# A change to a kernel

A Trainium2 kernel in Tile for eight cores. Each change is traced through the code before it is run; then its result is given, and at the end why.

## The inputs

The reference program's inputs, by name, type and shape, before any split over the cores:

~~~text
L0_attn_x: bfloat16 [8, 512, 128]
L0_ffn_gate_weight: bfloat16 [64, 128]
L0_ffn_e_bias: bfloat16 [64]
L0_ffn_w1: bfloat16 [64, 64, 128]
L0_ffn_w2: bfloat16 [64, 128, 64]
L0_ffn_w3: bfloat16 [64, 64, 128]
L0_ffn_shared_gate: bfloat16 [128, 128]
L0_ffn_shared_up: bfloat16 [128, 128]
L0_ffn_shared_down: bfloat16 [128, 128]
~~~

## The kernel

This version passes the check below.

~~~python
import ml_dtypes
import numpy as np
import concourse.bass as bass
from concourse import mybir
BF = mybir.dt.bfloat16
FP16 = mybir.dt.float16
F32 = mybir.dt.float32
ACT = mybir.ActivationFunctionType
ALU = mybir.AluOpType
AX = mybir.AxisListType
GROUPS = [list(range(8))]
def input_shard_spec():
    a = ("core_a", "core_b", "hbm")
    return {
        "L0_attn_x": (a, None, None),
        "L0_ffn_w1": (a, None, None),
        "L0_ffn_w2": (a, None, None),
        "L0_ffn_w3": (a, None, None),
    }
def kernel(tc, ins, outs):
    nc = tc.nc
    x, gate, ebias = ins["L0_attn_x"], ins["L0_ffn_gate_weight"], ins["L0_ffn_e_bias"]
    w1, w2, w3 = ins["L0_ffn_w1"], ins["L0_ffn_w2"], ins["L0_ffn_w3"]
    sg, su, sd = ins["L0_ffn_shared_gate"], ins["L0_ffn_shared_up"], ins["L0_ffn_shared_down"]
    out = outs[0]
    bf = ml_dtypes.bfloat16
    ident = np.eye(128, dtype=np.float32)
    c = np.arange(896)[None, :]
    ustep = (c - 384 >= np.arange(128)[:, None]).astype(np.float32)
    cb_np = np.concatenate([ustep, np.repeat(np.eye(128)[:, :64], 64, axis=1)], axis=1).astype(bf)
    p = np.arange(128)
    tiny = np.broadcast_to(-(np.arange(64) + 1) * 1e-20, (128, 64)).astype(np.float32)
    hmask = (p[:, None] // 8 == np.arange(16)[None, :]).astype(np.float32)
    ca_np = np.concatenate([ident.astype(bf), hmask.view(bf)], axis=1)
    cf_np = np.concatenate([tiny, ident], axis=1).astype(np.float32)
    lt_np = (np.arange(8)[None, :] < np.arange(8)[:, None]).astype(np.float32)
    ca_d = nc.inline_tensor(ca_np, name="ca_tab")
    cb_d = nc.inline_tensor(cb_np, name="cb_tab")
    cf_d = nc.inline_tensor(cf_np, name="cf_tab")
    lt_d = nc.inline_tensor(lt_np, name="lt_tab")
    wk_d = nc.dram_tensor("wk_dram", [64, 512], BF)
    from contextlib import ExitStack
    BANK = 2048
    NPE = 0
    with ExitStack() as es:
        cp = es.enter_context(tc.sbuf_pool(name="const", bufs=1))
        wp = es.enter_context(tc.sbuf_pool(name="work", bufs=2))
        pp = es.enter_context(tc.psum_pool(name="pp", bufs=1))
        def ptile(shape, dt, tag, bank, bufs=1):
            return pp.tile(shape, dt, name=tag, tag=tag, offset=bank * BANK, bufs=bufs)
        def rt(shape, dt=F32):
            return ptile(shape, dt, "rt", 7)
        nmh = cp.tile([128, 1], F32, name="nmh")
        nc.gpsimd.memset(nmh[:], -0.5)
        zero = cp.tile([128, 512], BF, name="zero")
        nc.vector.memset(zero[:], 0.0)
        def warm(n, width=512):
            pz = ptile([128, 512], F32, "po", 6)
            for _ in range(n):
                nc.tensor.matmul(pz[:, 0:width], zero[:, 0:128], zero[:, 0:width], start=True, stop=True)
        mean_w = cp.tile([128, 1], BF, name="mean_w")
        nc.gpsimd.memset(mean_w[:], 1.0 / 512)
        warm(5)
        ca = cp.tile([128, 160], BF, name="ca")
        nc.scalar.dma_start(out=ca[:], in_=ca_d[:, :])
        x_sb = cp.tile([128, 4, 128], BF, name="x_sb")
        nc.sync.dma_start(out=x_sb[:], in_=x[0].rearrange("(k p) d -> p k d", p=128))
        cf = cp.tile([128, 192], F32, name="cf")
        nc.sync.dma_start(out=cf[:], in_=cf_d[:, :])
        idb = ca[:, 0:128]
        hm = ca[:, 128:160].bitcast(F32)
        tiny_t, idf = cf[:, 0:64], cf[:, 64:192]
        graw = cp.tile([64, 128], BF, name="graw")
        nc.sync.dma_start(out=graw[:], in_=gate[:, :])
        w13raw = cp.tile([128, 2, 4, 128], BF, name="w13raw")
        w2raw = cp.tile([128, 8, 64], BF, name="w2raw")
        nc.sync.dma_start(out=w13raw[:, 0], in_=w1.rearrange("e f h -> (e f) h").rearrange("(q p) h -> p q h", p=128))
        nc.sync.dma_start(out=w13raw[:, 1], in_=w3.rearrange("e f h -> (e f) h").rearrange("(q p) h -> p q h", p=128))
        nc.sync.dma_start(out=w2raw[:], in_=w2.rearrange("e h f -> h e f"))
        eb_b = cp.tile([128, 64], BF, name="eb_b")
        nc.sync.dma_start(out=eb_b[:], in_=ebias[:].unsqueeze(0).broadcast_to([128, 64]))
        sraw = cp.tile([128, 3, 128], BF, name="sraw")
        nc.sync.dma_start(out=sraw[:, 0], in_=sg[:, :])
        nc.sync.dma_start(out=sraw[:, 1], in_=su[:, :])
        nc.sync.dma_start(out=sraw[:, 2], in_=sd[:, :])
        cb = cp.tile([128, 896], BF, name="cb")
        nc.sync.dma_start(out=cb[:], in_=cb_d[:, 0:896])
        ust = cb[:, 0:896]
        sel = cp.tile([64, 4096], BF, name="sel")
        nc.sync.dma_start(out=sel[:], in_=cb_d[0:64, 896:4992])
        pid = nc.sync.partition_id()
        lt = cp.tile([64, 8], F32, name="lt")
        nc.sync.dma_start(out=lt[:], in_=lt_d[bass.ds(pid, 1), :].broadcast_to([64, 8]))
        xT = cp.tile([128, 512], BF, name="xT")
        pts2 = [ptile([128, 256], BF, "tt", 4, 2) for _ in range(2)]
        for k in range(4):
            nc.tensor.transpose(pts2[k // 2][:, (k % 2) * 128 : (k % 2 + 1) * 128], x_sb[:, k], idb)
        pmu = rt([128, 1])
        for k in range(4):
            nc.tensor.matmul(pmu[:], x_sb[:, k], mean_w[:], start=(k == 0), stop=(k == 3))
        nc.vector.tensor_copy(xT[:, 0:256], pts2[0][:])
        nc.scalar.copy(xT[:, 256:512], pts2[1][:])
        xm = cp.tile([128, 4, 16, 128], BF, name="xm")
        def mask(eng, s, h):
            eng.tensor_scalar(xm[:, s, h], xT[:, s * 128 : (s + 1) * 128], hm[:, h : h + 1], None, ALU.mult)
        for h in range(2):
            mask(nc.vector, 0, h)
        warm(2)
        musum = cp.tile([128, 1], F32, name="musum")
        muf = cp.tile([128, 16], F32, name="muf")
        mub = cp.tile([128, 2, 16], BF, name="mub")
        nc.vector.tensor_copy(musum[:], pmu[:])
        nc.vector.tensor_scalar(muf[:], hm, musum[:], None, ALU.mult)
        nc.vector.tensor_copy(mub[:, 0], muf[:])
        nc.vector.tensor_tensor(mub[:, 1], muf[:], mub[:, 0], ALU.subtract)
        for h in range(2, 4):
            mask(nc.vector, 0, h)
        V = cp.tile([128, 64, 9], FP16, name="V")
        ck = cp.tile([128, 64], F32, name="ck")
        PE = {mybir.EngineType.PE}
        def prep_values():
            pkey = rt([128, 4, 16])
            for k in range(4):
                for c in range(2):
                    nc.tensor.matmul(pkey[:, k], xT[:, k * 128 : (k + 1) * 128], mub[:, c], start=(c == 0), stop=(c == 1))
            nc.scalar.activation(ck[:], pkey[:].rearrange("p k h -> p (k h)"), ACT.Exp, scale=-1.0)
            nc.vector.tensor_copy(V[:, :, 8], ck[:])
            nc.vector.tensor_tensor(
                V[:, :, 0:8],
                x_sb[:].rearrange("p k (h d) -> p (k h) d", d=8),
                ck[:].unsqueeze(2).broadcast_to([128, 64, 8]),
                ALU.mult,
            )
        wmine = cp.tile([128, 3, 512], BF, name="wmine")
        wall = cp.tile([128, 8, 3, 512], BF, name="wall")
        sT = cp.tile([128, 3, 128], BF, name="sT")
        gT = cp.tile([128, 64], F32, name="gT")
        ebp = cp.tile([128, 64], F32, name="ebp")
        def prep_weights():
            for m in range(3):
                ptw = rt([128, 512], BF)
                for q in range(4):
                    src = w13raw[:, m, q] if m < 2 else w2raw[:].rearrange("p e f -> p (e f)")[:, q * 128 : (q + 1) * 128]
                    nc.tensor.transpose(ptw[:, q * 128 : (q + 1) * 128], src, idb)
                    if q == 1:
                        yield
                nc.vector.tensor_copy(wmine[:, m], ptw[:])
                yield
            pts = rt([128, 512], BF)
            for m in range(3):
                nc.tensor.transpose(pts[:, m * 128 : (m + 1) * 128], sraw[:, m], idb)
            nc.tensor.transpose(pts[:, 384:448], graw[:], idb[0:64, 0:64])
            yield
            nc.vector.tensor_copy(sT[:], pts[:, 0:384].rearrange("p (a b) -> p a b", a=3))
            nc.vector.tensor_copy(gT[:], pts[:, 384:448])
            nc.vector.tensor_scalar(ebp[:], eb_b[:], 0.5, None, ALU.add)
            yield
            with tc.collective(replica_groups=GROUPS, shared_outs=[wall[:]], sems=1) as cc:
                (recv,) = cc.sems
                cc.remote_dma_broadcast_einops(
                    wall[:].rearrange("p r m f -> p r (m f)"),
                    wmine[:].rearrange("p m f -> p (m f)"),
                    remote_sem=recv,
                    repeat="R p f -> S p R f",
                )
                yield
                cc.wait_inc(recv, 16, acquire=[wall[:]])
            yield
        x1 = cp.tile([128, 4, 128], F32, name="x1")
        x1T = cp.tile([128, 512], BF, name="x1T")
        Msel = cp.tile([128, 4, 64], BF, name="Msel")
        wTs = cp.tile([64, 512], F32, name="wTs")
        estash = cp.tile([128, 6, 16, 128], BF, name="estash")
        stash_ix = {(1, 0): 0, (2, 0): 1, (3, 0): 2, (2, 1): 3, (3, 1): 4, (3, 2): 5}
        def ln_stats(src):
            st = wp.tile([128, 6], F32, name="st")
            nc.vector.bn_stats(st[:], src)
            mv = wp.tile([128, 2], F32, name="mv", bufs=3)
            nc.vector.bn_aggr(mv[:], st[:])
            ve = wp.tile([128, 1], F32, name="ve")
            rs = wp.tile([128, 1], F32, name="rs", bufs=3)
            nc.gpsimd.tensor_scalar(ve[:], mv[:, 1:2], 1.0, 1e-5, ALU.mult, ALU.add)
            nc.gpsimd.tensor_tensor(rs[:], ve[:], nmh[:], ALU.pow)
            return mv, rs
        def layernorm(dst, src):
            mv, rs = ln_stats(src)
            nc.vector.tensor_scalar(dst, src, mv[:, 0:1], rs[:], ALU.subtract, ALU.mult)
        units = [(s_, h0, nh) for s_, nh in ((0, 2), (1, 2), (2, 4), (3, 8)) for h0 in range(0, 16, nh)]
        def scores(s, h0, nh):
            nk = 4 - s
            w = nh * 128
            ps = ptile([128, 1024], F32, "S", 0, 2)
            for jj in range(nk):
                for c in range(0, w, 512):
                    c1 = min(w, c + 512)
                    nc.tensor.matmul(
                        ps[:, jj * w + c : jj * w + c1],
                        xT[:, (s + jj) * 128 : (s + jj + 1) * 128],
                        xm[:, s, h0 : h0 + nh].rearrange("p h t -> p (h t)")[:, c:c1],
                        start=True,
                        stop=True,
                    )
            es_t = wp.tile([128, 1024], BF, name="es_t", bufs=5)
            nc.scalar.activation(es_t[:, 0 : nk * w], ps[:, 0 : nk * w], ACT.Exp)
            return es_t
        def keep_transposed(s, h0, nh, es_t):
            nk = 4 - s
            if nk == 1:
                return
            ptt = ptile([128, nk - 1, nh, 128], BF, "tt", 4, 2)
            for jj in range(1, nk):
                for i in range(nh):
                    nc.tensor.transpose(ptt[:, jj - 1, i], es_t[:, (jj * nh + i) * 128 : (jj * nh + i + 1) * 128], idb)
            i0 = stash_ix[(s + 1, s)]
            nc.vector.tensor_copy(estash[:, i0 : i0 + nk - 1, h0 : h0 + nh], ptt[:])
        def pv(s, h0, nh, es_t, po):
            for i in range(nh):
                h = h0 + i
                for j in range(4):
                    lhs = (
                        es_t[:, ((j - s) * nh + i) * 128 : ((j - s) * nh + i + 1) * 128]
                        if j >= s
                        else estash[:, stash_ix[(s, j)], h]
                    )
                    nc.tensor.matmul(po[:, h], lhs, V[:, j * 16 + h], start=(j == 0), stop=(j == 3))
        def route(s, po):
            rc = wp.tile([128, 16], F32, name="rc")
            nc.vector.reciprocal(rc[:], po[:, :, 8])
            att = wp.tile([128, 128], F32, name="att")
            nc.vector.tensor_tensor(
                att[:].rearrange("p (h d) -> p h d", d=8),
                po[:, :, 0:8],
                rc[:].unsqueeze(2).broadcast_to([128, 16, 8]),
                ALU.mult,
            )
            yield 0
            ys = wp.tile([128, 128], F32, name="ys", bufs=3)
            nc.vector.tensor_tensor(ys[:], att[:], x_sb[:, s], ALU.add)
            mv, rs = ln_stats(ys[:])
            yield 1
            nc.vector.tensor_scalar(x1[:, s], ys[:], mv[:, 0:1], rs[:], ALU.subtract, ALU.mult)
            yield 2
            p1 = ptile([128, 128], F32, "po", 6) if s == 3 else rt([128, 128])
            nc.tensor.transpose(p1[:], x1[:, s], idf)
            yield 3
            x1Tf = wp.tile([128, 128], F32, name="x1Tf")
            if s >= 2:
                nc.scalar.copy(x1Tf[:], p1[:])
                nc.scalar.copy(x1T[:, s * 128 : (s + 1) * 128], p1[:])
            else:
                nc.vector.tensor_copy(x1Tf[:], p1[:])
                nc.gpsimd.tensor_copy(x1T[:, s * 128 : (s + 1) * 128], x1Tf[:])
            yield 4
            pl = rt([128, 64])
            nc.tensor.matmul(pl[:], x1Tf[:], gT[:], start=True, stop=True)
            th = wp.tile([128, 64], F32, name="th", bufs=3)
            nc.scalar.activation(th[:], pl[:], ACT.Tanh, scale=0.5)
            sc = wp.tile([128, 64], F32, name="sc", bufs=3)
            nc.gpsimd.tensor_scalar(sc[:], th[:], 0.5, 0.5, ALU.mult, ALU.add)
            yield 5
            sfc = wp.tile([128, 64], F32, name="sfc")
            nc.vector.scalar_tensor_tensor(sfc[:], th[:], 0.5, ebp[:], ALU.mult, ALU.add)
            m8 = wp.tile([128, 8, 8], F32, name="m8")
            for gidx in range(8):
                nc.vector.max(m8[:, gidx], sfc[:, gidx * 8 : (gidx + 1) * 8])
            gs = wp.tile([128, 8], F32, name="gs")
            nc.vector.tensor_tensor(gs[:], m8[:, :, 0], m8[:, :, 1], ALU.add)
            gm = wp.tile([128, 8], F32, name="gm")
            nc.vector.max(gm[:], gs[:])
            yield 6
            tmp = wp.tile([128, 64], F32, name="tmp", bufs=3)
            nc.vector.scalar_tensor_tensor(
                tmp[:].rearrange("p (a b) -> p a b", b=8),
                gs[:].unsqueeze(2).broadcast_to([128, 8, 8]),
                gm[:, 3:4],
                sfc[:].rearrange("p (a b) -> p a b", b=8),
                ALU.is_ge,
                ALU.mult,
            )
            nc.vector.tensor_tensor(tmp[:], tmp[:], tiny_t, ALU.add)
            t8 = wp.tile([128, 8], F32, name="t8", bufs=3)
            nc.vector.max(t8[:], tmp[:])
            nc.vector.tensor_scalar(Msel[:, s], tmp[:], t8[:, 7:8], None, ALU.is_ge)
            yield 7
            wu = wp.tile([128, 64], F32, name="wu", bufs=3)
            den = wp.tile([128, 1], F32, name="den")
            nc.vector.scalar_tensor_tensor(wu[:], tmp[:], t8[:, 7:8], sc[:], ALU.is_ge, ALU.mult, accum_out=den[:])
            nc.vector.tensor_scalar(den[:], den[:], 1e-20, 0.4, ALU.add, ALU.mult)
            nc.vector.reciprocal(den[:], den[:])
            (nc.gpsimd if s == 0 else nc.vector).tensor_scalar(wu[:], wu[:], den[:], None, ALU.mult)
            yield 8
            pw = rt([64, 128])
            nc.tensor.transpose(pw[:], wu[:], idf)
            yield 9
            nc.scalar.copy(wTs[:, s * 128 : (s + 1) * 128], pw[:])
            yield 10
        prs = cp.tile([128, 17, 2, 512], BF, name="prs")
        def wtile(j, m):
            return sT[:, m] if j == 32 else wall[:, j // 4, m, (j % 4) * 128 : (j % 4 + 1) * 128]
        def ffn_in(q, t, pool):
            n = (t * 16 + q) % 3
            pgu = ptile([128, 2, 2, 256], F32, "S", 0, 2) if n < 2 else ptile([128, 2, 2, 256], F32, "X", 4)
            tok = slice(256 * t, 256 * t + 256)
            k = 2 if q < 16 else 1
            for m in range(2):
                for i in range(k):
                    nc.tensor.matmul(pgu[:, m, i], wtile(2 * q + i, m), x1T[:, tok], start=True, stop=True)
            sl = wp.tile([128, 2, 256], BF, name="sl", bufs=4)
            nc.scalar.activation(sl[:, 0:k], pgu[:, 0, 0:k], ACT.Silu)
            if q < 16 and pool:
                ub = wp.tile([128, 2, 256], BF, name="ub", bufs=3)
                nc.scalar.copy(ub[:], pgu[:, 1])
                nc.gpsimd.tensor_tensor(prs[:, q, :, tok], ub[:], sl[:], ALU.mult)
            else:
                nc.vector.tensor_tensor(prs[:, q, 0:k, tok], pgu[:, 1, 0:k], sl[:, 0:k], ALU.mult)
        pws = prep_weights()
        R = {}
        plan = {8: [0], 10: [0], 11: [0], 12: [0], 13: [0], 14: [0], 15: [0], 16: [1], 17: [1, 0], 18: [1], 19: [1, 1], 20: [1, 2], 21: [1, 2]}
        mixed = {mybir.EngineType.PE, mybir.EngineType.Activation, mybir.EngineType.DVE, mybir.EngineType.Pool}
        with tc.manual_schedule(engines=mixed):
            ets = {0: scores(*units[0])}
            prep_values()
            ets[1] = scores(*units[1])
            warm(2)
            po = {}
            for n in range(len(units) + 1):
                if n < 6:
                    for h in range(2 * n + 4, 2 * n + 6):
                        mask(nc.vector, 0, h)
                if n < 12:
                    for h in range(4 * n, 4 * n + 4):
                        mask(nc.gpsimd, 1 + h // 16, h % 16)
                if n + 2 < len(units):
                    ets[n + 2] = scores(*units[n + 2])
                if n < 1:
                    warm(1)
                if n < len(units):
                    keep_transposed(*units[n], ets[n])
                if n > 0:
                    u = units[n - 1]
                    if u[1] == 0:
                        po[u[0]] = ptile([128, 16, 9], F32, "po", 6)
                    pv(*u, ets.pop(n - 1), po[u[0]])
                    if n == len(units) or units[n][0] != u[0]:
                        R[u[0]] = route(u[0], po[u[0]])
                        next(R[u[0]])
                for b in plan.get(n, []):
                    next(R[b])
                if 2 <= n < 11 or n == 21:
                    next(pws)
            nxt = iter([(q, t) for t in range(2) for q in range(17)])
            def ffn(k=1, pool=None):
                for _ in range(k):
                    ffn_in(*next(nxt), pool)
            next(R[2])
            next(R[3])
            next(R[2])
            next(R[2])
            ffn(1, True)
            next(R[2])
            next(R[3])
            next(R[3])
            ffn(1, True)
            next(R[2])
            next(R[3])
            next(R[3])
            ffn(2, True)
            next(R[3])
            next(R[3])
            ffn(1, True)
            pc = ptile([64, 512], F32, "pc", 6)
            for s in range(4):
                nc.tensor.matmul(pc[:], Msel[:, s], ust[:, 384 - 128 * s : 896 - 128 * s], start=(s == 0), stop=(s == 3))
            cmine = cp.tile([64, 1], F32, name="cmine")
            nc.vector.tensor_copy(cmine[:], pc[:, 511:512])
            call = cp.tile([64, 8, 1], F32, name="call")
            with tc.collective(replica_groups=GROUPS, shared_outs=[call[:]], sems=1) as cc:
                (recv,) = cc.sems
                cc.remote_dma_broadcast_einops(call[:], cmine[:], remote_sem=recv, repeat="R p f -> S p R f")
                next(R[1])
                next(R[2])
                next(R[3])
                ffn(1, False)
                for b in range(4):
                    next(R[b])
                    next(R[b])
                ffn(1, False)
                cc.wait_inc(recv, 16, acquire=[call[:]])
            ffn(1, False)
        cl = cp.tile([64, 8], F32, name="cl")
        nc.vector.tensor_tensor(cl[:], call[:].rearrange("p r f -> p (r f)"), lt[:], ALU.mult)
        thr = cp.tile([64, 1], F32, name="thr")
        nc.vector.reduce_sum(thr[:], cl[:], axis=AX.X)
        nc.vector.tensor_scalar(thr[:], thr[:], -1.0, 128.5, ALU.mult, ALU.add)
        wk = cp.tile([64, 512], BF, name="wk")
        nc.vector.scalar_tensor_tensor(wk[:], pc[:], thr[:], wTs[:], ALU.is_le, ALU.mult)
        nc.sync.dma_start(out=wk_d[:, :], in_=wk[:])
        wbc = cp.tile([128, 32, 512], BF, name="wbc")
        for t in range(2):
            for q in range(NPE // 2, 16, 5):
                q1 = min(16, q + 5)
                for h in range(2):
                    nc.sync.dma_start(
                        out=wbc[64 * h : 64 * h + 64, 2 * q : 2 * q1, 256 * t : 256 * t + 256],
                        in_=wk_d[4 * q : 4 * q1, 256 * t : 256 * t + 256]
                        .rearrange("(j e) t -> e j t", e=2)[h]
                        .unsqueeze(0)
                        .broadcast_to([64, 2 * (q1 - q), 256]),
                    )
        for q, t in nxt:
            ffn_in(q, t, q % 4 == 1)
        for q in range(NPE // 2):
            pb_ = ptile([128, 2, 512], F32, "S", 0, 2)
            for i in range(2):
                j = 2 * q + i
                nc.tensor.matmul(pb_[:, i], sel[:, j * 128 : (j + 1) * 128], wk[:], start=True, stop=True)
            nc.scalar.copy(wbc[:, 2 * q : 2 * q + 2], pb_[:])
        fin = cp.tile([128, 4, 128], BF, name="fin")
        every = cp.tile([128, 8, 2, 256], BF, name="every")
        for t in range(2):
            pacc = ptile([128, 2, 128], F32, "pacc", 6, 2)
            nc.tensor.matmul(pacc[:].rearrange("p a b -> p (a b)"), zero[:, 0:128], zero[:, 0:256], start=True, stop=False, skip_group_check=True)
            for q in [16] + list(range(16)):
                if q < 16:
                    pw_ = wp.tile([128, 2, 256], BF, name="pwt", bufs=4)
                    eng = nc.gpsimd if q % 4 == 3 else nc.vector
                    eng.tensor_tensor(
                        pw_[:], prs[:, q, :, 256 * t : 256 * t + 256], wbc[:, 2 * q : 2 * q + 2, 256 * t : 256 * t + 256], ALU.mult
                    )
                for i in range(2 if q < 16 else 1):
                    for s in range(2):
                        lhs = pw_[:, i, s * 128 : (s + 1) * 128] if q < 16 else prs[:, 16, 0, 256 * t + s * 128 : 256 * t + (s + 1) * 128]
                        nc.tensor.matmul(pacc[:, s], lhs, wtile(2 * q + i, 2), start=False, stop=(q == 15 and i == 1), skip_group_check=True)
            for s in range(2):
                y2 = wp.tile([128, 128], F32, name="y2")
                nc.vector.tensor_tensor(y2[:], pacc[:, s], x1[:, 2 * t + s], ALU.add)
                layernorm(fin[:, 2 * t + s], y2[:])
            with tc.collective(replica_groups=GROUPS, shared_outs=[every[:, :, t]], sems=1) as cc:
                (recv,) = cc.sems
                cc.remote_dma_broadcast_einops(
                    every[:, :, t],
                    fin[:, 2 * t : 2 * t + 2].rearrange("p a b -> p (a b)"),
                    remote_sem=recv,
                    repeat="R p f -> S p R f",
                )
                cc.wait_inc(recv, 16, acquire=[every[:, :, t]])
            for s in range(2):
                (nc.sync if s == 0 else nc.scalar).dma_start(
                    out=out.rearrange("r (k p) d -> k p r d", p=128)[2 * t + s],
                    in_=every[:, :, t, s * 128 : (s + 1) * 128],
                )
~~~

## The check

Each version is built for the chip and then run in the instruction-level simulator with its race detector on. The run must end, and the outputs must be finite and agree with the reference within bounds. A version can fail by a data race, a semaphore race, a deadlock, NaN or inf, wrong values, a read of memory that it has not written, or a refusal by the build. The simulator fills memory that was never written with NaN and refuses most reads of bytes that still belong to an earlier tile. Tile gives a tile its slot at its first write; tiles of one tag take their slots in the order in which the code first writes them, while other ready work may be reordered; a deadlock over slots is found when the kernel is built.

## Change 1, to the kernel above

~~~diff
--- before.py
+++ after.py
@@ -113,7 +113,7 @@
         nc.vector.tensor_scalar(muf[:], hm, musum[:], None, ALU.mult)
         nc.vector.tensor_copy(mub[:, 0], muf[:])
         nc.vector.tensor_tensor(mub[:, 1], muf[:], mub[:, 0], ALU.subtract)
-        for h in range(2, 4):
+        for h in range(2, 8):
             mask(nc.vector, 0, h)
         V = cp.tile([128, 64, 9], FP16, name="V")
         ck = cp.tile([128, 64], F32, name="ck")
@@ -298,7 +298,7 @@
         def wtile(j, m):
             return sT[:, m] if j == 32 else wall[:, j // 4, m, (j % 4) * 128 : (j % 4 + 1) * 128]
         def ffn_in(q, t, pool):
-            n = (t * 16 + q) % 3
+            n = (t * 16 + q + 2) % 3
             pgu = ptile([128, 2, 2, 256], F32, "S", 0, 2) if n < 2 else ptile([128, 2, 2, 256], F32, "X", 4)
             tok = slice(256 * t, 256 * t + 256)
             k = 2 if q < 16 else 1
@@ -315,7 +315,12 @@
                 nc.vector.tensor_tensor(prs[:, q, 0:k, tok], pgu[:, 1, 0:k], sl[:, 0:k], ALU.mult)
         pws = prep_weights()
         R = {}
-        plan = {8: [0], 10: [0], 11: [0], 12: [0], 13: [0], 14: [0], 15: [0], 16: [1], 17: [1, 0], 18: [1], 19: [1, 1], 20: [1, 2], 21: [1, 2]}
+        pre = {10: [0], 11: [0], 18: [1], 19: [1], 22: [2]}
+        plan = {8: [0], 10: [0], 11: [0], 12: [0], 13: [0], 14: [0], 16: [1], 18: [1], 19: [1], 20: [2, 1], 21: [1], 22: [2]}
+        nxt = iter([(q, t) for t in range(2) for q in range(17)])
+        def ffn(k=1, pool=None):
+            for _ in range(k):
+                ffn_in(*next(nxt), pool)
         mixed = {mybir.EngineType.PE, mybir.EngineType.Activation, mybir.EngineType.DVE, mybir.EngineType.Pool}
         with tc.manual_schedule(engines=mixed):
             ets = {0: scores(*units[0])}
@@ -324,18 +329,27 @@
             warm(2)
             po = {}
             for n in range(len(units) + 1):
-                if n < 6:
-                    for h in range(2 * n + 4, 2 * n + 6):
-                        mask(nc.vector, 0, h)
-                if n < 12:
-                    for h in range(4 * n, 4 * n + 4):
-                        mask(nc.gpsimd, 1 + h // 16, h % 16)
+                if n < 8:
+                    for h in (2 * n, 2 * n + 1):
+                        nc.gpsimd.tensor_scalar(
+                            xm[:, 2:4, h], xT[:, 256:512].rearrange("p (s t) -> p s t", s=2), hm[:, h : h + 1], None, ALU.mult
+                        )
+                for b in pre.get(n, []):
+                    next(R[b])
                 if n + 2 < len(units):
                     ets[n + 2] = scores(*units[n + 2])
                 if n < 1:
                     warm(1)
                 if n < len(units):
                     keep_transposed(*units[n], ets[n])
+                if n < 2:
+                    for h in range(8 + 4 * n, 12 + 4 * n):
+                        mask(nc.vector, 0, h)
+                elif n < 8:
+                    for h in range((n - 2) * 3, min(16, (n - 1) * 3)):
+                        mask(nc.vector, 1, h)
+                if n >= 21:
+                    ffn(1, True)
                 if n > 0:
                     u = units[n - 1]
                     if u[1] == 0:
@@ -346,16 +360,13 @@
                         next(R[u[0]])
                 for b in plan.get(n, []):
                     next(R[b])
-                if 2 <= n < 11 or n == 21:
+                if 2 <= n < 11 or n == 20:
                     next(pws)
-            nxt = iter([(q, t) for t in range(2) for q in range(17)])
-            def ffn(k=1, pool=None):
-                for _ in range(k):
-                    ffn_in(*next(nxt), pool)
-            next(R[2])
             next(R[3])
             next(R[2])
             next(R[2])
+            next(R[3])
+            next(R[3])
             ffn(1, True)
             next(R[2])
             next(R[3])
@@ -363,9 +374,7 @@
             ffn(1, True)
             next(R[2])
             next(R[3])
-            next(R[3])
-            ffn(2, True)
-            next(R[3])
+            ffn(1, True)
             next(R[3])
             ffn(1, True)
             pc = ptile([64, 512], F32, "pc", 6)
~~~

### Trace

1. The diff, hunk by hunk.
 - Pre-loop masks: `range(2, 4)` becomes `range(2, 8)`; DVE writes `xm[:, 0, 2..7]`.
 - `ffn_in`: `n = (t * 16 + q + 2) % 3`; this rotates use of PSUM tags "S" (banks 0-3, two slots) and "X" (banks 4-5).
 - `pre` is added, `plan` changes, and `nxt` and `ffn` move above the manual schedule.
 - Loop masks: Pool writes `xm[:, 2:4, h]` for n < 8. DVE writes s=0 for n < 2 and s=1 for n = 2..7.
 - `ffn(1, True)` runs at n = 21 and 22; the tenth `next(pws)` moves from n=21 to n=20.
 - After the loop, the `next(R[..])` and `ffn` calls are rearranged.

2. Units: s=0 is 0-7 and s=1 is 8-15 (two heads each), s=2 is 16-19 (four), s=3 is 20-21 (eight). `scores(*units[n + 2])` runs at trip n. Does any score read `xm` before its mask is written in program order?
 - s=0: units 0 and 1 need heads 0-3, and 0-7 precede the loop. At n=0, unit 2 needs 4,5; at n=1, unit 3 needs 6,7. At n=2, unit 4 needs 8,9, written at n=0 by `range(8 + 4 * n, 12 + 4 * n)`. At n=5, unit 7 needs 14,15, written at n=1.
 - s=1: n=2 writes 0-2, n=3 writes 3-5, n=4 6-8, n=5 9-11, n=6 12-14, n=7 only 15. Unit 8 at n=6 needs 0,1; unit 9 at n=7 needs 2,3; unit 15 at n=13 needs 14,15. All are earlier.
 - s=2 and 3: n=0..7 write heads 0..15 of both rows. Unit 16 is scored at n=14.
 No head is missed.

3. Is the new Pool operand right? `xm[:, 2:4, h]` is [128, 2, 128]. `xT[:, 256:512].rearrange("p (s t) -> p s t", s=2)` has the same shape, and its rows are columns 256-383 and 384-511, exactly blocks 2 and 3. The scalar is `hm[:, h : h + 1]`, fp32 in SBUF. All operands are in SBUF; the Trainium skill forbids GpSimd only PSUM. `xT[:, 256:512]` is written by `nc.scalar.copy` before the loop. Each Q7 core stays on its own partitions here, so the skill's cross-core warning is not met.

4. Generator counts; `route` yields 0 to 10.
 - R[0]: created at n=8 (yield 0), plan 8: 1, pre 10: 2, plan 10: 3, pre 11: 4, plan 11: 5, then n=12, 13, 14: 6, 7, 8. The final double calls give 9 and 10.
 - R[1]: n=16: 0, 1; n=18: 2, 3; n=19: 4, 5; n=20: 6; n=21: 7; inside the collective 8, then 9, 10.
 - R[2]: n=20: 0, 1; pre 22: 2; plan 22: 3; after the loop 4, 5, then 6, then 7; collective 8, 9, 10.
 - R[3]: n=22: 0; after the loop 1; 2, 3; 4; the unchanged line between the last two hunks, `next(R[3])` in the kernel, gives 5; then 6; then 7; collective 8, 9, 10.
 No StopIteration, and every `Msel` (yield 7) precedes the `pc` matmuls. `pre` never names a route before its creation.

5. `prep_weights`: six yields from the m loop, 7 after the `pts` transposes, 8 after the copies, 9 after the broadcast, 10 after the wait. n=2..10 gives nine calls, so `gT` and `ebp` are written at n=9 and the broadcast is issued at n=10. R[0] now reads `gT` at n=11 and `ebp` at n=12, still later. The tenth call at n=20 runs `cc.wait_inc(recv, 16, acquire=[wall[:]])`.

6. Does `ffn` at n=21 read unready data? It reads `wall`, acquired at n=20, and `x1T[:, 0:256]`. Columns 0-127 come at pre 11 and 128-255 at pre 19, in step 4 of R[0] and R[1]. Both are written first, and Tile supplies the cross-engine waits. The six `ffn` calls before `pc` and three after cover q=0..8 of t=0; no columns of s=2 or s=3 are used. The later `for q, t in nxt` consumes the other 25.

7. PSUM. The rotation now gives q=0 X, q=1 S, q=2 S, q=3 X. X lies over "tt" (banks 4-5). Is tt still live at n=21? `keep_transposed` returns at once for s=3, so the last tt tile is unit 19's at n=19, and its DVE copy is issued there. No tt tile is written after X. The S tile of unit 21 is scored at n=19 and read by its exp in the same call, so q=1 at n=22 gets a slot.
 At the t boundary, q=16 of t=0 gives 18 % 3 = 0, q=0 of t=1 also 0 and q=1 of t=1 gives 1: S three times running, so the third reuses one of the two slots once its reads are done.

8. Tag "rt" has one slot. Could a route tile be written while an older one still has reads later in the code? R[0]: `p1` written at plan 10, read at pre 11, `pl` at plan 11; the weight tiles ended at n=9. R[1]: `p1` at plan 18, read at pre 19, `pl` at plan 19. R[2]: `p1` at plan 22; only R[3] step 1 (no PSUM) comes before R[2] step 4 reads it, then `pl`. R[3] puts `p1` in "po" and `pl` in "rt" after R[2]'s `pl` was read. R[3]'s `p1` follows the step-0 reads of `po[3]`, and `pc` in bank 6 follows the step-4 reads. No nested lifetimes.

9. Work tags across routes. Tag `wu` has three slots, yet R[0]..R[3] all reach yield 8 before any reaches yield 9: four tiles. R[3]'s write on DVE must wait until PE transposes R[0]'s `wu`. Does PE reach that? Ahead of it on PE stand the `pc` matmuls and `ffn` q=6, tag X, whose prior user q=3 was read by ACT for `sl` and `ub`. Neither needs the blocked DVE write. The rt slot is free once ACT's tanh read R[3]'s `pl`. ACT's Silu for q=6 needs an `sl` slot last held by q=2, whose Pool reader is earlier. So R[0]'s transpose runs and DVE resumes; no cycle.
 `tmp`, `t8`, `sc`: R[1], R[2], R[3] are the three alive at once, and there are three slots. `ys`, `mv`, `rs`: at most R[2] and R[3] overlap. `x1Tf` and `sfc`: R[2]'s is read at its steps 5 and 7, at most two live. `es_t`: units n-1 to n+2 are four of five.

10. In-order engines: could an earlier queue entry wait on a later one of another engine? Apart from step 9, every reader of a recycled slot precedes the new writer in program order, including `ub` (three slots, Pool reads) and `sl` (four). Pool's shorter mask list also ends at n=7, before R[0]'s `ln_stats` at n=8. Nothing closes a loop.

11. Values: the masks do the same products on other engines, and the FFN order changes only slots. No accumulation order changes, so the reference bound is not strained.

12. Weighing: no fault found. The riskiest new access is `ffn(1, True)` at n=21, reading `wall` and `x1T` and writing X over tt; it is closed by `next(pws)` at n=20, R[1] step 4 at pre 19, and the last tt copy at n=19. The remaining doubt is tight slot reuse in the reordered tail. The forecast is a pass.

Verdict before the run: it passes the check (chance of passing: 88 in 100).

### Result

The version passed the check.

## Why change 1 passed

A near version failed with a data race:

~~~text
concourse.bass_interp.WorkerRaceCondition: Worker process crashed during simulation: 1 (exit code 1), 2 (exit code 1), 3 (exit code 1), 5 (exit code 1), 6 (exit code 1), 7 (exit code 1)
Worker 1 raised bass_rust.RaceCondition: Multi-core race on wall_178: prior op issued by core 0, current op issued by core 0 (detected on core 0)
READ(wall_178) without proper synchronization with prior op WRITE(wall_178) that updates collective_0_88 to 12, but this READ only waited on collective_0_88 >= 0.
[cut]
~~~

From that version to this one:

~~~diff
--- before.py
+++ after.py
@@ -361,5 +361,5 @@
                 for b in plan.get(n, []):
                     next(R[b])
-                if 2 <= n < 11 or n == 21:
+                if 2 <= n < 11 or n == 20:
                     next(pws)
             next(R[3])
~~~

The easiest place to break is the new `ffn(1, True)` at n = 21, whose matmuls take `wtile(2 * q + i, m)` from `wall`. `cc.wait_inc(recv, 16, acquire=[wall[:]])` executes nothing by itself; it makes this core's later accesses of `wall` wait for the count. So the tenth `next(pws)`, which reaches that line, must precede the first `wall` read in program order.

Nine calls at n = 2 to 10 end at the bare `yield` after the broadcast. Trip 20 makes the tenth, and trip 21 reads `wall`.

In the near version the tenth call sat at n == 21. There `if n >= 21: ffn(1, True)` comes earlier in the same trip than `next(pws)`, so the first FFN matmuls were traced before the declaration. The message reports the effect of that: a READ of `wall_178` "only waited on collective_0_88 >= 0", against a write bringing the semaphore to 12. The pair is named by buffer only; that the READ is the q = 0 matmul of trip 21 is likely. The starting kernel also called at n == 21 but ran its first `ffn` after the loop. The rule comes from the code's order and the settled meaning of `cc.wait_inc`, with the message agreeing.

On a chip. No chip run of this version is shown, and a pass in the simulator leaves that open.

The trace in hindsight. The forecast was right. Steps 5 and 6 decided it: they count nine calls by n=10, the tenth at n=20, and the `wall` reads from n=21, and step 12 names that as the riskiest access. Six `ffn` calls before `pc`, three after, 25 left, and four `wu` tiles in three slots all stand. Step 11 is wrong that the FFN order changes only slots: five `True` calls become six, so q=5 of t=0 moves from `ffn(1, False)` to `ffn(1, True)`, where `nc.scalar.copy(ub[:], pgu[:, 1])` rounds that operand to BF16 before the product; the outputs still stayed within the bounds. Step 6 attributes `x1T` readiness to waits supplied by Tile, which is sound for local buffers; for `wall` the declaration is what supplies the wait. The result settles the doubt over slot reuse of `wu` in the tail: the build found no cycle.

To carry over. When a consumer of a remotely written buffer moves earlier, check that the `cc.wait_inc` acquiring that buffer is still traced before it, including the order of statements inside one loop trip.
